# Two-layer MetaFormer: convolution token mixing and top-2 expert feed-forward

A Trainium2 kernel in raw Bass, and a series of changes to it. Each change is traced through the code, then its result is given.

The kernel takes 4608 tokens as 36 tiles of 128 through two layers; each layer mixes tokens by convolution, gates them, sorts them by expert pair and runs 99 expert units. PE, ACT, DVE, Pool and SP each run one hand-written stream, and counting semaphores alone order them. Eight PSUM banks are shared under many names: `banks[0]` serves `bank_mean`, `bank_count` and `bank_xt`, while `banks[4]` and `banks[5]` serve `bank_tp`, `bank_h` and layer 0's `bank_w1`. SBUF slabs are shared as well; during routing the DVE scratch `tmp` and later the one-hot table `onehot_lo` are both views of `slab_b`. In the expert loop PE computes `hidden` and `output`, ACT applies `gelu` and `high`, and DVE runs `low` and `add_y` with rings of two to four slots.

## The inputs

The reference program's inputs, by name, type and shape:

~~~text
x: float32 [8, 128, 24, 24]
L0_conv_wdw: float32 [4, 32, 1, 3, 3]
L0_conv_bdw: float32 [4, 32]
L0_conv_gdw: float32 [4, 32]
L0_conv_bedw: float32 [4, 32]
L0_conv_mdw: float32 [4, 32]
L0_conv_vdw: float32 [4, 32]
L0_conv_ws: float32 [4, 4, 1, 1]
L0_conv_bs: float32 [4]
L0_conv_gs: float32 [4]
L0_conv_bes: float32 [4]
L0_conv_ms: float32 [4]
L0_conv_vs: float32 [4]
L0_conv_wo: float32 [128, 128, 1, 1]
L0_conv_bo: float32 [128]
L0_conv_go: float32 [128]
L0_conv_beo: float32 [128]
L0_conv_mo: float32 [128]
L0_conv_vo: float32 [128]
L0_ffn_gate_w: float32 [128, 8]
L0_ffn_gate_b: float32 [8]
L0_ffn_w1: float32 [8, 128, 512]
L0_ffn_b1: float32 [8, 512]
L0_ffn_w2: float32 [8, 512, 128]
L0_ffn_b2: float32 [8, 128]
L1_conv_conv_w: float32 [128, 8, 3, 3]
L1_conv_bn1_gamma: float32 [128]
L1_conv_bn1_beta: float32 [128]
L1_conv_bn2_gamma: float32 [128]
L1_conv_bn2_beta: float32 [128]
L1_conv_prelu_a: float32 [128]
L1_ffn_gate_w: float32 [128, 8]
L1_ffn_gate_b: float32 [8]
L1_ffn_w1: float32 [8, 128, 512]
L1_ffn_b1: float32 [8, 512]
L1_ffn_w2: float32 [8, 512, 128]
L1_ffn_b2: float32 [8, 128]
~~~

## The kernel

This version passes the check below. Parts that the changes do not touch are left out, as marked.

~~~python
from contextlib import ExitStack
import concourse.bass as bass
from concourse import mybir
F32 = mybir.dt.float32
F16 = mybir.dt.float16
BF16 = mybir.dt.bfloat16
I32 = mybir.dt.int32
ALU = mybir.AluOpType
ACT = mybir.ActivationFunctionType
AX = mybir.AxisListType
P = 128
B, C, H, W = 8, 128, 24, 24
HW = H * W
T = B * HW
NT = T // P
E, F, TOPK = 8, 512, 2
FC = F // P
CQ = C // 4
RATES = (1, 6, 12, 18)
CONV_GROUPS = 16
GI = C // CONV_GROUPS
CH = HW // 2
NCH = T // CH
RH = H // 2
HALF = B // 4
NBATCH = 4
TB = NT // NBATCH
GT = 3
NGRP = NT // GT
GPB = TB // GT
CPB = NCH // NBATCH
ROWW = C + E
LAND = 6
NCLS = E * (E - 1) // 2
COL0 = [sum(E - 1 - i for i in range(a)) for a in range(E - 1)]
UNITS = TOPK * NT + NCLS - 1
NU = UNITS + 1
EH = E // 2
B1K = 40
XS, WS_, HS = 64.0, 64.0, 16.0
LN_EPS_T, LN_EPS_C, BN_EPS = 1e-5, 1e-6, 1e-5
HP, WP = H + 2, W + 2
def metaformer_kernel(nc, t, out):
# ... lines 44 to 46 left out
    with ExitStack() as ctx:
        def sb(name, shape, dt):
            return ctx.enter_context(nc.sbuf_tensor(name, shape, dt))
        def sem(name):
            return ctx.enter_context(nc.semaphore(name))
        ctx.enter_context(nc.allow_non_contiguous_dma(reason="small parameter tables"))
        routed = [nc.dram_tensor(f"routed{l}", (T, ROWW), F32).ap() for l in range(2)]
        expert_out = [nc.dram_tensor(f"expert_out{l}", (T, C), F32).ap() for l in range(2)]
# ... lines 55 to 100 left out
        NA = NT * P // 2
        NB = NT * NT
# ... lines 103 to 139 left out
        tab_a = sb("tab_a", [1, NU], I32)
        block_mean = sb("block_mean", [P, P], F32)
        all_mean = sb("all_mean", [P, P], F32)
        mix = sb("mix", [P, P], F32)
# ... lines 144 to 159 left out
        code = sb("code", [P, TOPK, NT], F32)
        small = sb("small", [P, 16], F32)
        bn_sums = sb("bn_sums", [P, NCH, 6], F32)
        bn1 = sb("bn1", [P, 4], F32)
        bn2 = sb("bn2", [P, 12], F32)
        banks = [ctx.enter_context(nc.psum_tensor(f"bank{i}", [P, 512], F32)) for i in range(8)]
        bank_mean = bank_z = (banks[0], banks[1])
        bank_var = bank_tp = (banks[4], banks[5])
        bank_dw = bank_o = bank_conv = (banks[2], banks[3])
        bank_tn = (banks[0], banks[1])
        bank_prep = banks[2]
        bank_cw = (banks[4], banks[5], banks[0])
        bank_count, bank_within = (banks[0], banks[1]), (banks[2], banks[3])
        bank_inv = banks[7][:, 288:288 + 2 * NT]
        bank_unit = banks[6][:, 288:288 + 2 * NU]
        bank_start = banks[6][:, 288 + 2 * NU:288 + 2 * NU + E]
        bank_w1 = ([banks[k] for k in (7, 6, 4, 5, 4, 5, 4, 5)], [banks[k] for k in (6, 7, 2, 3)])
        bank_xt, bank_y = (banks[0], banks[1]), (banks[2], banks[3])
        bank_h = (banks[4], banks[5], banks[6], banks[7])
        consts = sem("consts"); mean_blocks = sem("mean_blocks"); mask_ready = sem("mask_ready")
        class_const = sem("class_const"); fold_const = sem("fold_const")
        par_ready = sem("par_ready"); diag_ready = sem("diag_ready")
        ld_par = sem("ld_par"); ld_branch = sem("ld_branch"); ld_wdw = sem("ld_wdw")
        ld_ws = sem("ld_ws"); ld_wo = sem("ld_wo"); ld_conv = sem("ld_conv"); ld_gate = sem("ld_gate")
        ld_xic = [sem(f"ld_xic{h}") for h in range(HALF)]
        ld_x = sem("ld_x")
        bias_zero = sem("bias_zero"); ld_b1 = sem("ld_b1"); ld_b2 = sem("ld_b2"); b1_high = sem("b1_high")
        bias_ready = sem("bias_ready"); pick_ready = sem("pick_ready")
        ld_w = [[sem(f"ld_w{k}_{l}") for k in (1, 2)] for l in range(2)]
        w1_ready = [sem(f"w1_ready{l}") for l in range(2)]
        w1hi_ready = [sem(f"w1hi_ready{l}") for l in range(2)]
        w1lo_ready = [sem(f"w1lo_ready{l}") for l in range(2)]
# ... lines 192 to 207 left out
        tstd = [sem(f"tstd{l}") for l in range(2)]
        lg_shift = [sem(f"lg_shift{l}") for l in range(2)]
        lg_exp = [sem(f"lg_exp{l}") for l in range(2)]
        class_ready = [sem(f"class_ready{l}") for l in range(2)]
# ... lines 212 to 214 left out
        xhi_ready = [sem(f"xhi_ready{l}") for l in range(2)]
        rows_ready = [sem(f"rows_ready{l}") for l in range(2)]
        rows_stored = [[sem(f"rows_stored{l}_{n}") for n in range(2)] for l in range(2)]
        onehot_ready = [sem(f"onehot_ready{l}") for l in range(2)]
# ... lines 219 to 233 left out
        y_ready = [sem(f"y_ready{l}") for l in range(2)]
        acc_done = [sem(f"acc_done{l}") for l in range(2)]
        scattered = sem("scattered")
        ld_y = [sem(f"ld_y{n}") for n in range(NBATCH)]
# ... lines 238 to 246 left out
        ENG = mybir.EngineType
# ... lines 248 to 253 left out
        BEHIND = 22
        N_FOLD = 4
        N_CLASS = 1 + 2 * (E - 1)
        N_CONSTS = 29
        N_BRANCH, N_PAR = 5 + 5, 5 + 5
        N_SETUP = 1 + 2 + 9
        W2_PIECES = 16
        N_PE = (1, 2)
        BN_ORDER = ((0, 1, 2, 3), (0, 2, 3, 1))
        def normed(h, g):
            before = h * (4 + N_PE[0])
            return before + sum(2 if m < N_PE[h] else 1 for m in BN_ORDER[h][:BN_ORDER[h].index(g) + 1])
        def tile_of(u):
            return min(u // TOPK, NT - 1)
        block = ctx.enter_context(nc.Block())
        @block.sync
        def _(sp):
# ... lines 271 to 299 left out
            def store_rows(l, n):
                sp.wait_ge(rows_ready[l], n + 1)
                sp.dma_start(routed[l][n * TB * P:(n + 1) * TB * P, :].rearrange("(t p) w -> p t w", p=P),
                             rows[:, n % 2]).then_inc(rows_stored[l][n % 2], 16)
# ... lines 304 to 331 left out
        def _(pool):
            count = [0]
            def const(ins):
                ins.then_inc(consts, 1)
                count[0] += 1
            pool.memset(block_mean[:], 0.0).then_inc(mean_blocks, 1)
            for b in range(4):
                pool.wait_ge(mean_blocks, 1 + b)
                pool.memset(block_mean[CQ * b:CQ * b + CQ, CQ * b:CQ * b + CQ], 1.0 / C).then_inc(mean_blocks, 1)
            pool.wait_ge(mean_blocks, 5)
            pool.memset(b1_stage, 0.0).then_inc(bias_zero, 1)
            pool.memset(b2_stage, 0.0).then_inc(bias_zero, 1)
# ... lines 344 to 407 left out
            def pick_table():
                pool.memset(gates[:], 0.0).then_inc(pick_ready, 1)
                pool.tensor_tensor(pick3[:], identb[:, 0:E], identb[:, 32:32 + E], ALU.add).then_inc(pick_ready, 1)
                pool.wait_ge(pick_ready, 2)
                pool.tensor_tensor(pick3[:], pick3[:], identb[:, 64:64 + E], ALU.add).then_inc(pick_ready, 1)
                pool.wait_ge(pick_ready, 3)
                pool.tensor_copy(pick3x[:].rearrange("p (e m) -> p e m", e=E),
                                 pick3[:].unsqueeze(2).to_broadcast([P, E, P])).then_inc(pick_ready, 1)
            def experts(l):
                def gather(i):
                    if i >= LAND:
                        pool.wait_ge(xt_copied[l], i - LAND + 1)
                    pool.indirect_dma_start(land[:, i % LAND, :], None, routed[l],
                                            bass.IndirectOffsetOnAxis(ap=inv[:, i:i + 1], axis=0))\
                        .then_inc(gathered[i % LAND], 16)
                def scatter(m):
                    pool.wait_ge(acc_done[l], min(TOPK * (m + 1) + NCLS - 1, UNITS))
                    pool.indirect_dma_start(expert_out[l], bass.IndirectOffsetOnAxis(ap=inv[:, m:m + 1], axis=0),
                                            acc[:, m * P:(m + 1) * P], None).then_inc(scattered, 16)
                pool.wait_ge(tp_ready[l], NGRP)
                pool.wait_ge(inv_ready, l + 1)
                for n in range(2):
                    pool.wait_ge(rows_stored[l][n], 32)
                for i in range(NT):
                    gather(i)
                    pool.memset(acc[:, i * P:(i + 1) * P], 0.0).then_inc(acc_zero, 1)
                    if i >= BEHIND:
                        scatter(i - BEHIND)
                for m in range(NT - BEHIND, NT):
                    scatter(m)
# ... lines 438 to 445 left out
        def _(sc):
# ... lines 447 to 455 left out
            def split_b1(l):
                sc.wait_ge(ld_b1, 64)
                nc.scalar.activation(b1h[:, l], b1_stage[:, l], ACT.Copy, scale=WS_).then_inc(b1_high, 1)
            def prepare_0():
                sc.wait_ge(setup_var, 1)
                nc.scalar.activation(fold[:, 8:15], fold[:, 0:7], ACT.Sqrt).then_inc(setup_sqrt, 1)
                sc.wait_ge(prep_t, 3)
                nc.scalar.activation(wo_t[:], banks[3][:, 0:P], ACT.Copy).then_inc(setup_act, 1)
                sc.wait_ge(ld_conv, 16)
                nc.scalar.activation(convw_sign.rearrange("p (i t) -> p i t", t=9), convw, ACT.Sign)\
                  .then_inc(setup_act, 1)
# ... lines 467 to 472 left out
            def norm_half(h):
                for q in (2 * h, 2 * h + 1):
                    c0 = (q % 2) * CH
                    sc.wait_ge(centred, q + 1)
                    nc.scalar.activation(sq[:, :, c0:c0 + CH], xic[:, :, h, c0:c0 + CH], ACT.Square)\
                      .then_inc(sq_ready, 1)
            def norm_half_end(h):
                for q in (2 * h, 2 * h + 1):
                    sc.wait_ge(vare_ready, q + 1)
                    nc.scalar.activation(std[:, q, :], std[:, q, :], ACT.Sqrt).then_inc(std_ready, 1)
            def bn(h, g):
                if h == 0:
# ... lines 485 to 520 left out
            def root(l):
                sc.wait_ge(tvar[l], 1)
                nc.scalar.activation(rstd[:], rstd[:], ACT.Sqrt, scale=1.0 / (XS * XS)).then_inc(tstd[l], 1)
            def exps(l):
                sc.wait_ge(lg_shift[l], 1)
                nc.scalar.activation(expd, logit, ACT.Exp).then_inc(lg_exp[l], 1)
            def xn_rows(l, n):
                sc.wait_ge(tok_scale[l], 1)
                if n >= 2:
                    sc.wait_ge(rows_ready[l], n - 1)
                for j in range(TB * n, TB * n + TB):
                    ins = nc.scalar.activation(xnf[n % 2][:, j % TB, :], tok[:, j, 0:C], ACT.Identity,
# ... lines 533 to 574 left out
            def w1_high(l, q):
                sc.wait_ge(w1_ready[l], q + 1)
                nc.scalar.activation(w1hi[l][q // 2][:, q % 2 * F:(q % 2 + 1) * F], bank_w1[l][q % len(bank_w1[l])][:], ACT.Copy)\
                    .then_inc(w1hi_ready[l], 1)
            def experts(l):
                def gelu(u):
                    sc.wait_ge(h_ready[l], u + 1)
                    if u >= 3:
                        sc.wait_ge(hlo_ready[l], u - 2)
                    nc.scalar.activation(ring_h[:, u % 3, :], bank_h[u % 4][:], ACT.Gelu, scale=1.0 / (XS * WS_))\
                        .then_inc(gelu_ready[l], 1)
                def high(u):
                    sc.wait_ge(gelu_ready[l], u + 1)
                    if u >= 3:
                        sc.wait_ge(y_ready[l], u - 2)
                    nc.scalar.activation(ring_hhi[:, u % 3, :], ring_h[:, u % 3, :], ACT.Copy, scale=HS)\
                        .then_inc(hhi_ready[l], 1)
                gelu(0)
                for u in range(UNITS):
                    if u + 1 < UNITS:
                        gelu(u + 1)
                    high(u)
                    if l == 0 and u % 4 == 3 and u // 4 - 2 in range(W2_PIECES):
                        w2_high_1(u // 4 - 2)
            def norm_tokens():
                for n in range(NBATCH):
                    sc.wait_ge(var1, n + 1)
                    at = rstd[:, TB * n:TB * n + TB]
                    nc.scalar.activation(at, at, ACT.Sqrt).then_inc(std1, 1)
                    sc.wait_ge(scale1, n + 1)
                    for j in range(TB):
# ... lines 606 to 617 left out
                sc.wait_ge(bn_var, 1)
                nc.scalar.activation(bn1[:, 2:3], bn1[:, 2:3], ACT.Sqrt).then_inc(bn_std, 1)
                sc.wait_ge(signs_zero, 1)
                sc.wait_ge(bn1_ready, 1)
# ... lines 622 to 624 left out
                                         ACT.Sign, bias=bn1[:, 3:4], scale=bn1[:, 2:3]).then_inc(signs_ready, 1)
                for j in range(NCH):
                    sc.wait_ge(conv_ready, j + 1)
                    nc.scalar.activation(slab_b[:, j * CH:(j + 1) * CH], bank_conv[j % 2][:, 0:CH], ACT.Copy)\
                      .then_inc(conv_copied, 1)
                sc.wait_ge(bn_var, 2)
                nc.scalar.activation(bn2[:, 2:3], bn2[:, 2:3], ACT.Sqrt).then_inc(bn_std, 1)
            def prelu_batch(n):
                cols = slice(CPB * n * CH, CPB * (n + 1) * CH)
                sc.wait_ge(u_ready, n + 1)
                nc.scalar.activation(slab_c[:, cols], slab_c[:, cols], ACT.Relu, bias=bn2[:, 3:4])\
                  .then_inc(relu_ready, 1)
                sc.wait_ge(relu_ready, n + 1)
                nc.scalar.activation(slab_c[:, cols], slab_c[:, cols], ACT.Identity, bias=bn2[:, 6:7],
                                     scale=bn2[:, 5:6]).then_inc(prelu_ready, 1)
            split_b1(0)
            norm_half(0)
            norm_half_end(0)
            norm_half(1)
            prepare_0()
            norm_half_end(1)
            for q in (0, 1):
                w1_high(0, q)
            split_b1(1)
            bn(0, 0)
            w2_high_0()
            for g in BN_ORDER[0][1:]:
                bn(0, g)
            for g in BN_ORDER[1]:
                bn(1, g)
            mix_batch(0)
# ... lines 656 to 681 left out
        def _(v):
            chain = [0]
            def link(ins):
                chain[0] += 1
                ins.then_inc(dve, 1)
                v.wait_ge(dve, chain[0])
            def mark(ins):
                chain[0] += 1
                ins.then_inc(dve, 1)
                return chain[0]
            TT, TS, STT = v.tensor_tensor, v.tensor_scalar, v.scalar_tensor_tensor
            nw = GI * 9
            def fold_variances():
# ... lines 695 to 701 left out
                link(v.bn_aggr(small[:, 6:8], small[:, 0:6]))
                TS(fold[:, 6:7], small[:, 7:8], nw / (nw - 1.0), None, ALU.mult).then_inc(setup_var, 1)
            def diagonals(g):
                v.wait_ge(consts, N_CONSTS)
                v.wait_ge(ld_wdw, 64)
                for k in range(9):
                    TS(diag[g][k], ident[:], wdw[:, g, k:k + 1], None, ALU.mult).then_inc(diag_ready, 1)
# ... lines 709 to 713 left out
                def col(a, w):
                    return par[:, a:a + w]
# ... lines 716 to 725 left out
            def prepare_0():
                v.wait_ge(ld_gate, 64)
                for l in range(2):
                    STT(out=turned[l][:, C:ROWW], in0=gate_w[l][:], scalar=1.0 / XS,
                        in1=bank_prep[:, 2 * P + l * E:2 * P + (l + 1) * E], op0=ALU.mult, op1=ALU.subtract)\
                        .then_inc(setup_dve, 1)
                v.wait_ge(ld_ws, 64)
                link(v.tensor_reduce(convw_abs[:, 0:CQ], ident[:].rearrange("p (g c) -> p c g", g=4), AX.X, ALU.add))
                TT(mix[:].rearrange("p (c o) -> p c o", o=4), convw_abs[:, 0:CQ].unsqueeze(2).to_broadcast([P, CQ, 4]),
                   ws_b[:].unsqueeze(1).to_broadcast([P, CQ, 4]), ALU.mult).then_inc(setup_dve, 1)
            def b1_low(l):
                v.wait_ge(b1_high, l + 1)
                low = slice(32, 32 + E)
                STT(out=b1h[low, l], in0=b1_stage[low, l], scalar=WS_, in1=b1h[low, l], op0=ALU.mult, op1=ALU.subtract)\
                    .then_inc(bias_ready, 1)
# ... lines 741 to 765 left out
            def xic_q(q):
                return xic[:, :, q // 2, (q % 2) * CH:(q % 2) * CH + CH]
            def centre(q):
                v.wait_ge(mean_ready, q + 1)
                TT(xic_q(q), xic_q(q), bank_mean[q % 2][:, 0:CH].unsqueeze(1).to_broadcast([P, 4, CH]), ALU.subtract)\
                    .then_inc(centred, 1)
            def variance(q):
                v.wait_ge(var_ready, q + 1)
                TS(std[:, q, :], bank_var[q % 2][:, 0:CH], LN_EPS_C, None, ALU.add).then_inc(vare_ready, 1)
            def divide(q):
                v.wait_ge(std_ready, q + 1)
                link(v.reciprocal(std[:, q, :], std[:, q, :]))
                v.wait_ge(sq_ready, q + 1)
                TT(xic_q(q), xic_q(q), std[:, q, :].unsqueeze(1).to_broadcast([P, 4, CH]), ALU.mult).then_inc(xn_ready, 1)
# ... lines 780 to 800 left out
            def add_batch(n):
                cols = slice(CPB * n * CH, CPB * (n + 1) * CH)
                v.wait_ge(ld_x, 64)
                v.wait_ge(or_ready, CPB * (n + 1))
                TT(slab_a[:, cols], slab_a[:, cols], orelu[n % 2][:], ALU.add).then_inc(stream[0], 1)
# ... lines 806 to 814 left out
            def batch_stats(l, n):
                token_stats(range(TB * n, TB * n + TB), tok_ready[l])
            over_e = lambda a: a.unsqueeze(2).to_broadcast([P, a.shape[1], E])
            over_t = lambda a: a.unsqueeze(1).to_broadcast([P, NT, E])
            def pick_pairs(l):
# ... lines 820 to 826 left out
                link(v.tensor_reduce(top[:], logit, AX.X, ALU.max))
                TT(logit, logit, over_e(top[:]), ALU.subtract).then_inc(lg_shift[l], 1)
                v.wait_ge(lg_shift[l], 1)
                link(STT(out=tmp, in0=logit, scalar=0.0, in1=over_t(rev[:]), op0=ALU.is_equal, op1=ALU.mult))
                link(v.tensor_reduce(code[:, 0, :], tmp, AX.X, ALU.max))
# ... lines 832 to 842 left out
            def pair_gates(l):
# ... lines 844 to 848 left out
                link(TT(tmp, tmp, expd, ALU.mult))
            def finish_rows(l, n):
                tiles = slice(TB * n, TB * n + TB)
                r = rows[:, n % 2]
                v.wait_ge(xhi_ready[l], n + 1)
                STT(out=r[:, :, C:ROWW], in0=tmp[:, tiles], scalar=1.0 / (WS_ * HS), in1=over_e(red[:, tiles]),
                    op0=ALU.mult, op1=ALU.mult)
                TT(r[:, :, C // 2:C].bitcast(F16), xnf[n % 2], r[:, :, 0:C // 2].bitcast(F16), ALU.subtract)\
                    .then_inc(rows_ready[l], 1)
            def route(l):
                if l == 0:
# ... lines 860 to 873 left out
                pair_gates(l)
                finish_rows(l, 0)
                if l == 0:
                    for q in (2, 3):
                        w1_low(0, q)
                rank_tokens(l)
                finish_rows(l, 1)
                sort_tokens(l)
            def pair_codes():
# ... lines 883 to 888 left out
            def rank_tokens(l):
                v.wait_ge(rank_ready[l], 1)
                nh = NCLS // 2 * NT
                one = onesf[:, 0:1].to_broadcast([P, nh])
                for k in range(2):
                    at = NT + k * nh
                    before = 0.0 if k == 0 else class_end[:, at - 1:at]
                    link(v.tensor_tensor_scan(class_end[:, at:at + nh], one, bank_count[k][:, 0:nh], before,
                                              ALU.mult, ALU.add))
                v.wait_ge(rank_ready[l], 2)
                for k in range(2):
                    m = mark(TT(class_pos[:, k * nh:(k + 1) * nh], class_end[:, NT + k * nh:NT + (k + 1) * nh],
                                bank_within[k][:, 0:nh], ALU.add))
                v.wait_ge(dve, m)
                link(TT(class_pos, class_pos, cls[:].rearrange("p c t -> p (c t)"), ALU.mult))
                link(v.tensor_reduce(rank[:], class_pos.rearrange("p (c t) -> p t c", c=NCLS), AX.X, ALU.add))
            def sort_tokens(l):
# ... lines 906 to 913 left out
                link(TT(hit, numbers.unsqueeze(1).to_broadcast(all_t), rank_hi[:].unsqueeze(2).to_broadcast(all_t),
                        ALU.is_equal))
                TT(onehot_hi[:, :, 0, :], hit, numbers.unsqueeze(2).to_broadcast(all_t), ALU.mult)
                TS(onehot_hi[:, :, 1, :], hit, part[:, 0:1], None, ALU.mult)
                if l == 0:
                    for q in (4, 5):
                        w1_low(0, q)
                finish_rows(l, 2)
                finish_rows(l, 3)
                v.wait_ge(rows_ready[l], NBATCH)
                for q in range(NBATCH):
                    some = [P, TB, P]
                    TT(onehot_lo[:, TB * q:TB * q + TB, :], iota[:].unsqueeze(1).to_broadcast(some),
                       rank[:, TB * q:TB * q + TB].unsqueeze(2).to_broadcast(some), ALU.is_equal)\
                        .then_inc(onehot_ready[l], 1)
                pres, incl, start = present[:, 0], present[:, 1], present[:, 2, 0:1]
                uidx, last = present[:, 3], present[:, 2, 1:2]
                over = work[:, E * NCLS:E * NCLS + NCLS]
                link(TS(over, ends, tile_at[:, 0:1], None, ALU.is_gt))
                link(STT(out=over, in0=begins, scalar=tile_at[:, 1:2], in1=over, op0=ALU.is_lt, op1=ALU.mult))
                big = work[:, 0:E * NCLS].rearrange("p (e c) -> p e c", e=E)
                link(TT(big, in_class[:].rearrange("p (e c) -> p e c", e=E),
                        over.unsqueeze(1).to_broadcast([P, E, NCLS]), ALU.mult))
                link(v.tensor_reduce(pres, big, AX.X, ALU.max))
                v.tensor_copy(present_bf[:], pres).then_inc(present_ready, 1)
                link(v.tensor_tensor_scan(incl, onesf[:, 0:E], pres, 0.0, ALU.mult, ALU.add))
                v.wait_ge(inverse_done, l + 1)
                link(v.tensor_copy(rank_hi[:], bank_inv[:, 0:NT]))
                STT(out=inv[:], in0=rank_hi[:], scalar=float(P), in1=bank_inv[:, NT:2 * NT], op0=ALU.mult,
                    op1=ALU.add).then_inc(inv_ready, 1)
                if l == 0:
                    for q in (6, 7):
                        w1_low(0, q)
                v.wait_ge(start_done, l + 1)
                link(v.tensor_reduce(start, bank_start, AX.X, ALU.add))
# ... lines 949 to 963 left out
                TS(tab_g[:], unit_row[:, 1, :], float(NT * E), None, ALU.min).then_inc(table_ready, 1)
            def w1_low(l, q):
                v.wait_ge(w1hi_ready[l], q + 1)
                half = slice(q % 2 * F, (q % 2 + 1) * F)
                STT(out=w1lo[l][q // 2][:, half], in0=bank_w1[l][q % len(bank_w1[l])][:], scalar=1.0, in1=w1hi[l][q // 2][:, half],
                    op0=ALU.mult, op1=ALU.subtract).then_inc(w1lo_ready[l], 1)
            def w2_low_0(c):
# ... lines 971 to 983 left out
            def experts(l):
                def copy_xt(i):
                    v.wait_ge(xt_ready[l], i + 1)
                    v.tensor_copy(gates[:, i * E:(i + 1) * E], land[:, i % LAND, C:ROWW])
                    v.tensor_copy(xt[:, i * 2 * P:(i + 1) * 2 * P], bank_xt[i % 2][:].bitcast(F16)[:, 0:2 * P])\
                        .then_inc(xt_copied[l], 1)
                def low(u):
                    v.wait_ge(hhi_ready[l], u + 1)
                    STT(out=ring_hlo[:, u % 3, :], in0=ring_h[:, u % 3, :], scalar=HS, in1=ring_hhi[:, u % 3, :],
                        op0=ALU.mult, op1=ALU.subtract).then_inc(hlo_ready[l], 1)
                def add_y(u, g, a):
                    v.wait_ge(y_ready[l], u + 1)
                    v.wait_ge(acc_zero, NT * l + tile_of(u) + 1)
                    if u > 0:
                        v.wait_ge(acc_done[l], u)
                    at = acc[:, bass.ds(a, P)]
                    STT(out=at, in0=bank_y[u % 2][:, 0:C], scalar=gates[:, bass.ds(g, 1)], in1=at, op0=ALU.mult,
                        op1=ALU.add).then_inc(acc_done[l], 1)
                v.wait_ge(table_ready, 4 * (l + 1))
                for i in range(3):
                    copy_xt(i)
                low(0)
                for u in range(UNITS):
                    if u % 4 == 0:
                        g = table_values(ENG.DVE, tab_g, u, NT * E)
                        a = table_values(ENG.DVE, tab_a, u, (NT - 1) * P)
                    if u % 2 == 0 and u // 2 + 3 < NT:
                        copy_xt(u // 2 + 3)
                    if u + 1 < UNITS:
                        low(u + 1)
                    add_y(u, g[u % 4], a[u % 4])
                    if l == 0 and u % 4 == 1 and u // 4 - 3 in range(W2_PIECES):
                        w2_low_1(u // 4 - 3)
                    if l == 0 and u == 84:
                        prepare_1()
            def sum_batch(l, n):
                tiles = slice(n * TB, (n + 1) * TB)
                v.wait_ge(ld_y[n], 16 * (l + 1))
                TT(tok[:, tiles, 0:C], tok[:, tiles, 0:C], tok_c[:, tiles, :], ALU.add).then_inc(sum_ready[l], 1)
# ... lines 1023 to 1097 left out
            for q in (0, 1):
                w1_low(0, q)
            pair_codes()
            route(0)
            experts(0)
            for q in range(E):
                w1_low(1, q)
            norm_tokens()
            v.wait_ge(bn2_ready, 1)
            for n in range(NBATCH):
                prelu_batch(n)
            route(1)
            experts(1)
            for n in range(NBATCH):
                sum_batch(1, n)
        @block.tensor
        def _(pe):
            mm, tr = nc.tensor.matmul, nc.tensor.transpose
            def prepare_0():
                pe.wait_ge(consts, N_CONSTS)
                pe.wait_ge(ld_branch, 16 * N_BRANCH)
                pe.wait_ge(ld_par, 16 * N_PAR)
                tr(bank_prep[:, 0:35], par_rows[0:35, :], ident[0:35, 0:35]).then_inc(prep_t, 1)
                pe.wait_ge(ld_wo, 16)
                tr(banks[3][:, 0:P], wo_raw, ident[:]).then_inc(prep_t, 1)
                pe.wait_ge(ld_gate, 64)
                for l in range(2):
                    ins = mm(bank_prep[:, 2 * P + l * E:2 * P + (l + 1) * E], all_mean[:], gate_w[l][:],
                             start=True, stop=True)
                ins.then_inc(prep_t, 1)
            def prepare_1():
                pe.wait_ge(setup_dve, N_SETUP)
                for k in range(3):
                    for m in range(3):
                        ins = tr(bank_cw[k][:].bitcast(BF16)[:, m * P:(m + 1) * P], convw_full[3 * k + m],
                                 identb[:])
                    ins.then_inc(convw_tp, 1)
            def mean(q):
                if q % 2 == 0:
                    pe.wait_ge(ld_xic[q // 2], 16 * 4)
                if q == 0:
                    pe.wait_ge(mean_blocks, 5)
                if q >= 2:
                    pe.wait_ge(centred, q - 1)
                c0 = (q % 2) * CH
                for g in range(4):
                    ins = mm(bank_mean[q % 2][:, 0:CH], block_mean[:], xic[:, g, q // 2, c0:c0 + CH],
                             start=(g == 0), stop=(g == 3))
                ins.then_inc(mean_ready, 1)
            def variance(q):
                c0 = (q % 2) * CH
                pe.wait_ge(sq_ready, q + 1)
                if q >= 2:
                    pe.wait_ge(vare_ready, q - 1)
                for g in range(4):
                    ins = mm(bank_var[q % 2][:, 0:CH], block_mean[:], sq[:, g, c0:c0 + CH],
                             start=(g == 0), stop=(g == 3))
                ins.then_inc(var_ready, 1)
            def taps(h, g):
                pe.wait_ge(xn_ready, 2 * h + 2)
                pe.wait_ge(diag_ready, 9 * (g + 1))
                for r in range(2):
# ... lines 1160 to 1170 left out
                    for n, (k, dy, dx, y0, y1, x0, x1) in enumerate(inside):
                        xv = xic[:, g, h, :].rearrange("p (y x) -> p y x", x=W)[:, y0 + dy:y1 + dy, x0 + dx:x1 + dx]
                        yv = bank_dw[r][:, 0:CH].rearrange("p (y x) -> p y x", x=W)[:, y0 - RH * r:y1 - RH * r, x0:x1]
                        ins = mm(yv, diag[g][k], xv, start=(n == 0), stop=(n == len(inside) - 1))
                    ins.then_inc(dw_ready, 1)
            def mix_batch(n):
                def z(j):
# ... lines 1178 to 1181 left out
                    if j == 0:
                        pe.wait_ge(centred, 4)
                    mm(bank_z[j % 2][:, 0:CH], mix[:], ycm[:, b, r * CH:r * CH + CH], start=True, stop=True)\
                        .then_inc(z_ready, 1)
                def o(j):
                    pe.wait_ge(zr_ready, j + 1)
                    if j >= 2:
                        pe.wait_ge(or_ready, j - 1)
                    pe.wait_ge(bn_ready, normed(1, N_PE[1] - 1))
                    mm(bank_o[j % 2][:, 0:CH], wo_t[:], zrelu[j % 2], start=True, stop=True)\
                        .then_inc(o_ready, 1)
                z(CPB * n)
# ... lines 1194 to 1197 left out
            def transpose_batch(l, n):
                pe.wait_ge(stream[l], n + 1)
                if l == 1:
                    pe.wait_ge(prelu_ready, n + 1)
                for u in range(GPB * n, GPB * n + GPB):
                    if u >= 2:
                        pe.wait_ge(tok_ready[l], u - 1)
                    for m in range(GT):
                        cols = slice((u * GT + m) * P, (u * GT + m + 1) * P)
                        tv = bank_tp[u % 2][:, m * ROWW:(m + 1) * ROWW]
                        ins = mm(tv, slab_a[:, cols], turned[l][:], start=True, stop=(l == 0))
                        if l == 1:
                            ins = mm(tv, slab_c[:, cols], turned[l][:], start=False, stop=True)
                    ins.then_inc(tp_ready[l], 1)
            def rank_tokens(l):
                pe.wait_ge(class_ready[l], 2)
                nh = NCLS // 2 * NT
                for stat, to in ((onesb, bank_count), (upto, bank_within)):
                    for k in range(2):
                        ins = mm(to[k][:, 0:nh], stat[:], cls[:].rearrange("p c t -> p (c t)")[:, k * nh:(k + 1) * nh],
                                 start=True, stop=True)
                    ins.then_inc(rank_ready[l], 1)
            def fold_w1(l, q):
                c, h = divmod(q, 2)
                if q == 0:
                    pe.wait_ge(fold_const, N_FOLD)
                    pe.wait_ge(bias_ready, (1, 3)[l])
                    pe.wait_ge(ld_w[l][0], 16 * (E, 1)[l])
                if l == 0 and q in (2, 3):
                    pe.wait_ge(tok_ready[0], NGRP)
                if q >= 4:
                    pe.wait_ge(w1lo_ready[l], q - 1 if l == 0 else q - 3)
                bank = bank_w1[l][q % len(bank_w1[l])]
                if l == 0:
                    src = w1_stage[q]
                else:
                    src = slab_d[:, 0:E * F].rearrange("p (e c f) -> p e c f", e=E, c=FC)[:, EH * h:EH * h + EH, c, :]
                mm(bank[:], fold64[:], src, start=True, stop=False)
                for j in range(EH):
                    e = EH * h + j
                    ins = mm(bank[:, j * P:(j + 1) * P], pick[:, e:e + 1].to_broadcast([B1K, P]),
                             b1h[:, l, c * P:(c + 1) * P], start=False, stop=(j == EH - 1))
                ins.then_inc(w1_ready[l], 1)
            def invert(l):
                for i in range(NT):
                    if i % TB == 0:
                        pe.wait_ge(onehot_ready[l], i // TB + 1)
                    ins = mm(bank_inv, onehot_lo[:, i, :], onehot_hi[:, i].rearrange("p k m -> p (k m)"),
                             start=(i == 0), stop=(i == NT - 1))
                ins.then_inc(inverse_done, 1)
                pe.wait_ge(present_ready, l + 1)
                mm(bank_start, earlier[:], present_bf[:], start=True, stop=True).then_inc(start_done, 1)
                pe.wait_ge(unit_ready, l + 1)
                for e in range(1, E):
                    mm(bank_unit[:, 0:NU], onesb[:], unit_eq[:, e, :], start=(e == 1), stop=(e == E - 1))
                mm(bank_unit[:, NU:2 * NU], onesb[:], unit_gt, start=True, stop=True).then_inc(unit_done, 1)
            def experts(l):
                def turn(i):
                    pe.wait_ge(gathered[i % LAND], 16 * (l * (NT // LAND) + i // LAND + 1))
                    if i >= 2:
                        pe.wait_ge(xt_copied[l], i - 1)
                    for k in range(2):
                        ins = tr(bank_xt[i % 2][:].bitcast(F16)[:, k * P:(k + 1) * P],
                                 land[:, i % LAND, k * C // 2:(k + 1) * C // 2].bitcast(F16), ident16[:])
                    ins.then_inc(xt_ready[l], 1)
                def hidden(u):
                    xhi, xlo = xt[:, bass.ds(x_of[u], P)], xt[:, bass.ds(x_of[u] + P, P)]
                    hi = [w[:, bass.ds(e_of[u], P)] for w in w1hi[l]]
# ... lines 1266 to 1268 left out
                    for w in hi + lo:
                        pe.lower_ap(w, for_matmul_weights=True)
                    pe.wait_ge(xt_copied[l], tile_of(u) + 1)
                    if u >= 4:
                        pe.wait_ge(gelu_ready[l], u - 3)
                    for c in range(FC):
                        hv = bank_h[u % 4][:, c * P:(c + 1) * P]
                        mm(hv, hi[c], xhi, start=True, stop=False)
                        mm(hv, hi[c], xlo, start=False, stop=False)
                        ins = mm(hv, lo[c], xhi, start=False, stop=True)
                    ins.then_inc(h_ready[l], 1)
                def output(u):
                    bias = pick3x[:, bass.ds(e_of[u], P)]
                    hi = [w[:, bass.ds(e_of[u], C)] for w in w2hi[l]]
                    lo = [w[:, bass.ds(e_of[u], C)] for w in w2lo[l]]
                    pe.lower_ap(bias, for_matmul_weights=True)
                    for w in hi + lo:
                        pe.lower_ap(w)
                    if u >= 2:
                        pe.wait_ge(acc_done[l], u - 1)
                    yv = bank_y[u % 2][:, 0:C]
                    mm(yv, bias, b2s[:, l], start=True, stop=False)
                    pe.wait_ge(hhi_ready[l], u + 1)
                    for c in range(FC):
                        h = ring_hhi[:, u % 3, c * P:(c + 1) * P]
                        mm(yv, h, hi[c], start=False, stop=False)
                        mm(yv, h, lo[c], start=False, stop=False)
                    pe.wait_ge(hlo_ready[l], u + 1)
                    for c in range(FC):
                        ins = mm(yv, ring_hlo[:, u % 3, c * P:(c + 1) * P], hi[c], start=False, stop=(c == FC - 1))
                    ins.then_inc(y_ready[l], 1)
                e_of, x_of = {}, {}
                def units(u):
                    for k, (e, x) in enumerate(zip(table_values(ENG.PE, tab_e, u, (E - 1) * P),
                                                   table_values(ENG.PE, tab_x, u, (NT - 1) * 2 * P))):
                        e_of[u + k], x_of[u + k] = e, x
# ... lines 1305 to 1311 left out
                for u in range(3):
                    hidden(u)
                for u in range(UNITS):
                    if u % 2 == 0 and u // 2 + 3 < NT:
                        turn(u // 2 + 3)
                    if u + 3 < UNITS:
                        if (u + 3) % 4 == 0:
                            units(u + 3)
                        hidden(u + 3)
                    output(u)
            def norm_tokens():
                for u in range(NGRP):
                    n = u // GPB
                    pe.wait_ge(sum_ready[0], n + 1)
                    if u == 0:
                        pe.wait_ge(acc_done[0], UNITS)
                    if u >= 2:
                        pe.wait_ge(tp1_copied, 2 * u - 3)
# ... lines 1330 to 1333 left out
                    if u >= 2:
                        pe.wait_ge(tp1_copied, 2 * u - 2)
                    for m in range(GT):
                        ins = tr(bank_tn[u % 2][:, m * P:(m + 1) * P], tok_b[:, u * GT + m, :], ident[:])
                    ins.then_inc(tp1_ready, 1)
                for j in range(NCH):
                    b, r = j // 2, j % 2
                    pe.wait_ge(signs_ready, b + 1)
                    if j >= 2:
                        pe.wait_ge(conv_copied, j - 1)
                    for k in range(9):
                        ky, kx = k // 3, k % 3
                        ins = mm(bank_conv[j % 2][:, 0:CH].rearrange("p (y x) -> p y x", x=W), convw_t[:, k, :],
                                 signs[:, b, RH * r + ky:RH * r + ky + RH, kx:kx + W], start=(k == 0), stop=(k == 8))
                    ins.then_inc(conv_ready, 1)
            mean(0)
            mean(1)
            variance(0)
            variance(1)
            mean(2)
            mean(3)
            prepare_0()
            for q in (0, 1):
                fold_w1(0, q)
            variance(2)
            variance(3)
            pe.wait_ge(setup_dve, 2)
            pe.wait_ge(setup_act, 1)
            taps(0, 0)
            taps(1, 0)
            taps(1, 1)
# ... lines 1365 to 1382 left out
            invert(0)
            pe.wait_ge(w1lo_ready[0], E)
            experts(0)
            pe.wait_ge(acc_done[0], UNITS)
            prepare_1()
            for q in range(E):
                fold_w1(1, q)
            pe.wait_ge(w1lo_ready[1], E)
            pe.wait_ge(setup_act, 5)
            norm_tokens()
            for n in range(NBATCH):
                transpose_batch(1, n)
            rank_tokens(1)
            invert(1)
            experts(1)
            for u in range(NGRP):
                pe.wait_ge(sum_ready[1], u // GPB + 1)
                if u >= 2:
                    pe.wait_ge(out_ready, u - 1)
                if u == 0:
                    pe.wait_ge(acc_done[1], UNITS)
                for m in range(GT):
                    ins = tr(bank_tp[u % 2][:, m * P:(m + 1) * P], tok[:, u * GT + m, 0:C], ident[:])
                ins.then_inc(tpo_ready, 1)
_INS = ["x",
        *("L0_conv_" + n for n in ("wdw", "bdw", "gdw", "bedw", "mdw", "vdw", "ws", "bs", "gs", "bes", "ms", "vs",
                                   "wo", "bo", "go", "beo", "mo", "vo")),
        *("L0_ffn_" + n for n in ("gate_w", "gate_b", "w1", "b1", "w2", "b2")),
        *("L1_conv_" + n for n in ("conv_w", "bn1_gamma", "bn1_beta", "bn2_gamma", "bn2_beta", "prelu_a")),
        *("L1_ffn_" + n for n in ("gate_w", "gate_b", "w1", "b1", "w2", "b2"))]
def kernel(**inputs):
    import numpy as _np
    import concourse.bacc as _bacc
    from concourse import mybir as _mybir
    from concourse.bass_utils import run_bass_kernel_spmd as _run
    nc = _bacc.Bacc("TRN2", target_bir_lowering=False, num_devices=1)
    arrays, args = {}, {}
    for name in _INS:
        a = _np.ascontiguousarray(inputs[name])
        arrays[f"in_{name}_dram"] = a
        args[name] = nc.dram_tensor(f"in_{name}_dram", a.shape, _mybir.dt.from_np(a.dtype), kind="ExternalInput").ap()
    out = nc.dram_tensor("out_0_dram", (B, C, H, W), F32, kind="ExternalOutput").ap()
# ... lines 1425 to 1428 left out
~~~

## The check

Each version is built for the chip and then run in the instruction-level simulator with its race detector on. The run must end, and the outputs must be finite and agree with the reference within bounds. A version can fail by a data race (a PSUM bank conflict among them), a semaphore race, a deadlock, NaN or inf, wrong values, a read of memory that it has not written, or a refusal by the build. The simulator fills memory that was never written with NaN and refuses most reads of bytes that still belong to an earlier tile.

## Change 1, to the kernel above

~~~diff
--- before.py
+++ after.py
@@ -637,6 +637,8 @@
                 sc.wait_ge(relu_ready, n + 1)
                 nc.scalar.activation(slab_c[:, cols], slab_c[:, cols], ACT.Identity, bias=bn2[:, 6:7],
                                      scale=bn2[:, 5:6]).then_inc(prelu_ready, 1)
+            sc.wait_ge(mean_blocks, 5)
+            nc.scalar.activation(small[:, 15:16], block_mean[:, 0:1], ACT.Sqrt)
             split_b1(0)
             norm_half(0)
             norm_half_end(0)
@@ -1113,6 +1115,9 @@
         @block.tensor
         def _(pe):
             mm, tr = nc.tensor.matmul, nc.tensor.transpose
+            def keep_busy(bank, n, like):
+                for _ in range(n):
+                    mm(bank[:, 0:P], like, like, start=True, stop=True)
             def prepare_0():
                 pe.wait_ge(consts, N_CONSTS)
                 pe.wait_ge(ld_branch, 16 * N_BRANCH)
@@ -1210,6 +1215,8 @@
                             ins = mm(tv, slab_c[:, cols], turned[l][:], start=False, stop=True)
                     ins.then_inc(tp_ready[l], 1)
             def rank_tokens(l):
+                pe.wait_ge(lg_shift[l], 1)
+                keep_busy(banks[6], 40, identb[:])
                 pe.wait_ge(class_ready[l], 2)
                 nh = NCLS // 2 * NT
                 for stat, to in ((onesb, bank_count), (upto, bank_within)):
@@ -1239,14 +1246,19 @@
                              b1h[:, l, c * P:(c + 1) * P], start=False, stop=(j == EH - 1))
                 ins.then_inc(w1_ready[l], 1)
             def invert(l):
+                pe.wait_ge(rows_ready[l], NBATCH)
+                keep_busy(banks[0], 12, identb[:])
                 for i in range(NT):
                     if i % TB == 0:
+                        if i:
+                            keep_busy(banks[0], 6, identb[:])
                         pe.wait_ge(onehot_ready[l], i // TB + 1)
                     ins = mm(bank_inv, onehot_lo[:, i, :], onehot_hi[:, i].rearrange("p k m -> p (k m)"),
                              start=(i == 0), stop=(i == NT - 1))
                 ins.then_inc(inverse_done, 1)
                 pe.wait_ge(present_ready, l + 1)
                 mm(bank_start, earlier[:], present_bf[:], start=True, stop=True).then_inc(start_done, 1)
+                keep_busy(banks[0], 40, identb[:])
                 pe.wait_ge(unit_ready, l + 1)
                 for e in range(1, E):
                     mm(bank_unit[:, 0:NU], onesb[:], unit_eq[:, e, :], start=(e == 1), stop=(e == E - 1))
@@ -1346,6 +1358,8 @@
                         ins = mm(bank_conv[j % 2][:, 0:CH].rearrange("p (y x) -> p y x", x=W), convw_t[:, k, :],
                                  signs[:, b, RH * r + ky:RH * r + ky + RH, kx:kx + W], start=(k == 0), stop=(k == 8))
                     ins.then_inc(conv_ready, 1)
+            pe.wait_ge(mean_blocks, 5)
+            keep_busy(banks[6], 16, block_mean[:])
             mean(0)
             mean(1)
             variance(0)
@@ -1395,6 +1409,8 @@
             rank_tokens(1)
             invert(1)
             experts(1)
+            pe.wait_ge(acc_done[1], UNITS)
+            keep_busy(banks[6], 80, identb[:])
             for u in range(NGRP):
                 pe.wait_ge(sum_ready[1], u // GPB + 1)
                 if u >= 2:
~~~

Untracked dummy matmuls from a new `keep_busy` are issued into `banks[0]` and `banks[6]` at several points of the PE stream, some behind added waits, and ACT gains an early `Sqrt` into `small[:, 15:16]`. Two things are to be checked: whether every earlier reader of `banks[0]` and `banks[6]` has finished before `keep_busy` writes there, and whether each added wait is met without later PE work.

The first sixteen matmuls into `banks[6]` open the PE stream. In `rank_tokens(0)` that bank's last reader is `w1_low(0, 1)`, behind `w1hi_ready[0]` at 2; it stands ahead of `route(0)`, where DVE raises `lg_shift[0]`, and the Trainium skill's PSUM page makes VectorE strict FIFO. For layer 1, PE has passed `acc_done[0]` at 99 and `w1lo_ready[1]` at 8. The last eighty follow `acc_done[1]` at 99, which needs `gelu(98)`. In `banks[0]`, the linked scans of `bank_count` precede `finish_rows(l, 3)`, the fourth `rows_ready[l]`. Every earlier reader is finished.

Pool alone raises `mean_blocks` five times. `pair_gates` uses `expd`, which ACT writes after `lg_shift[l]`, and DVE awaits `rank_ready[l]`, and `inverse_done` and `start_done` at `l + 1`, only after `pair_gates(l)`. `v.wait_ge(rows_ready[l], NBATCH)` already precedes the first `onehot_ready[l]` that `invert` awaits. `acc_done[1]` needs outputs 0 to 98, all issued in `experts(1)`. No added wait depends on later PE work.

Verdict: it passes the check.

Result: the version passed the check.

## Change 2, to the kernel above

~~~diff
--- before.py
+++ after.py
@@ -173,7 +173,7 @@
         bank_inv = banks[7][:, 288:288 + 2 * NT]
         bank_unit = banks[6][:, 288:288 + 2 * NU]
         bank_start = banks[6][:, 288 + 2 * NU:288 + 2 * NU + E]
-        bank_w1 = ([banks[k] for k in (7, 6, 4, 5, 4, 5, 4, 5)], [banks[k] for k in (6, 7, 2, 3)])
+        bank_w1 = ([banks[k] for k in (7, 6)], [banks[k] for k in (6, 7, 2, 3)])
         bank_xt, bank_y = (banks[0], banks[1]), (banks[2], banks[3])
         bank_h = (banks[4], banks[5], banks[6], banks[7])
         consts = sem("consts"); mean_blocks = sem("mean_blocks"); mask_ready = sem("mask_ready")
~~~

The layer-0 list in `bank_w1` shrinks from eight entries over four banks to two, so all eight `fold_w1(0, q)` results alternate between `banks[7]` and `banks[6]`. Two things are to be checked: whether `fold_w1(0, q)` for `q` 2 and 3 writes only after `w1_low(0, q - 2)` has read the bank, and whether `w1_low(0, 6)` and `w1_low(0, 7)` read before `invert(0)` writes `bank_inv` and `bank_unit`.

For `q` 2 and 3 `fold_w1` waits for `tok_ready[0]` at 12, a count that names no `w1_low` and is raised by calls in lines left out. From `q` 4 the wait is `w1lo_ready[0]` at `q - 1`, which covers `w1_low(0, q - 2)`, the previous user of the same entry in a list of two. Reuse is covered from `q` 4 on; the last use of each bank remains.

`q` 6 now lands in `banks[7]`. All eight folds precede `invert(0)`, since the next PE line waits for `w1lo_ready[0]` at 8. The first matmul of `invert(0)` into `bank_inv`, columns 288:360 of `banks[7]`, waits for `onehot_ready[0]` at 1. Before raising it DVE has run `w1_low` for `q` 0 to 5, whose highest demand is `w1hi_ready[0]` at 6. `w1_high(0, 6)` gives the seventh.

By the printed waits that ACT read of `banks[7]` and the PE write are unordered, which the Trainium skill's PSUM page calls a collision. `w1_low(0, 6)` is a second fault: it sits behind `inverse_done` and reads 72 overwritten columns, after the first clash.

Verdict: it fails with a data race.

Result: the version failed with a data race.

~~~text
PsumBankConflict: PSUM bank conflict (core 0): PE WRITE(bank7) and the earlier Activation READ(bank7) both use PSUM bank 7, partitions 0-31, and nothing orders them: the earlier instruction is Activation instruction #135 and engine PE is only synchronized with Activation instructions through #134. Two engines may not access one 2048-byte PSUM bank within the same 32-partition quadrant at the same time, reads included and whether or not their bytes overlap (here partitions 0-127 on Activation and 0-127 on PE): the bank is one single-ported RAM per partition and the hardware does not arbitrate. On trn2 the NEFF runs to completion and NRT reports TRAINIUM_NC_ERROR_TYPE_PSUM_COLLISION (NRT_EXEC_COMPLETED_WITH_ERR, code 1004), a colliding read can return corrupted data and a colliding Activation or DVE write is mostly dropped; measured for every pairing of a PE write, an Activation read or write and a DVE read or write in one block, clean across quadrants and across banks. Order the two with a semaphore wait, or put them on different banks. (neuron-cc's scheduler fences such pairs, in a pass concourse does not run; Tile serializes the accesses to each PSUM bank.)
[cut]
~~~

## Change 3, on top of change 1

~~~diff
--- before.py
+++ after.py
@@ -1215,8 +1215,6 @@
                             ins = mm(tv, slab_c[:, cols], turned[l][:], start=False, stop=True)
                     ins.then_inc(tp_ready[l], 1)
             def rank_tokens(l):
-                pe.wait_ge(lg_shift[l], 1)
-                keep_busy(banks[6], 40, identb[:])
                 pe.wait_ge(class_ready[l], 2)
                 nh = NCLS // 2 * NT
                 for stat, to in ((onesb, bank_count), (upto, bank_within)):
@@ -1246,12 +1244,8 @@
                              b1h[:, l, c * P:(c + 1) * P], start=False, stop=(j == EH - 1))
                 ins.then_inc(w1_ready[l], 1)
             def invert(l):
-                pe.wait_ge(rows_ready[l], NBATCH)
-                keep_busy(banks[0], 12, identb[:])
                 for i in range(NT):
                     if i % TB == 0:
-                        if i:
-                            keep_busy(banks[0], 6, identb[:])
                         pe.wait_ge(onehot_ready[l], i // TB + 1)
                     ins = mm(bank_inv, onehot_lo[:, i, :], onehot_hi[:, i].rearrange("p k m -> p (k m)"),
                              start=(i == 0), stop=(i == NT - 1))
@@ -1415,8 +1409,6 @@
                 pe.wait_ge(sum_ready[1], u // GPB + 1)
                 if u >= 2:
                     pe.wait_ge(out_ready, u - 1)
-                if u == 0:
-                    pe.wait_ge(acc_done[1], UNITS)
                 for m in range(GT):
                     ins = tr(bank_tp[u % 2][:, m * P:(m + 1) * P], tok[:, u * GT + m, 0:C], ident[:])
                 ins.then_inc(tpo_ready, 1)
~~~

The `keep_busy` calls and their waits leave `rank_tokens` and the head and loop of `invert`, and the `acc_done[1]` wait leaves the final transpose loop. Two things are to be checked: whether `bank_count` in `banks[0]` has been read before the remaining `keep_busy` in `invert` writes there, and whether the last `bank_h` reads by `gelu` precede the final writes of `bank_tp`.

PE's `rank_tokens` fills 504 columns of `banks[0]` through `bank_count[0]`. DVE reads them with `tensor_tensor_scan` under `link`, which waits for that instruction to finish. In `route`, this precedes `sort_tokens(l)`, whose loop raises `onehot_ready[l]` four times. `invert` has waited for count 4 at `i` = 27, and for `present_ready`, when it reaches `keep_busy(banks[0], 40, identb[:])`. The read is over. `start=True` there clears bits of `banks[0]` only, while `bank_start` and `bank_unit` lie in `banks[6]`.

The final `bank_tp` uses `banks[4]` and `banks[5]`, which `gelu(96)` and `gelu(97)` read last among 99 units. Ahead of `keep_busy(banks[6], 80, identb[:])` the line `pe.wait_ge(acc_done[1], UNITS)` is kept, and it stands before the whole loop. Count 99 comes from `add_y(98)`, which needs `y_ready[1]` at 99; `output(98)` needs `hhi_ready[1]` at 99, and `high(98)` needs `gelu_ready[1]` at 99. All those bank reads end before `u == 0`; the deleted wait repeated a count already seen.

Verdict: it passes the check.

Result: the version passed the check.

## Change 4, to the kernel above

~~~diff
--- before.py
+++ after.py
@@ -926,6 +926,10 @@
                     TT(onehot_lo[:, TB * q:TB * q + TB, :], iota[:].unsqueeze(1).to_broadcast(some),
                        rank[:, TB * q:TB * q + TB].unsqueeze(2).to_broadcast(some), ALU.is_equal)\
                         .then_inc(onehot_ready[l], 1)
+                finish_rows(l, 3)
+                if l == 0:
+                    for q in (6, 7):
+                        w1_low(0, q)
                 pres, incl, start = present[:, 0], present[:, 1], present[:, 2, 0:1]
                 uidx, last = present[:, 3], present[:, 2, 1:2]
                 over = work[:, E * NCLS:E * NCLS + NCLS]
~~~

In `sort_tokens`, a further `finish_rows(l, 3)` and, for layer 0, a further `w1_low(0, q)` for `q` 6 and 7 are issued after the `onehot_lo` loop, the existing calls remaining. Two things are to be checked: whether no `store_rows` DMA is reading `rows[:, 1]` when `finish_rows` writes it, and whether `w1lo_ready[0]` reaching `E` still leaves banks and `w1lo` safe for `experts(0)`.

`store_rows(l, 3)` starts its DMA at `rows_ready[l]` = 4 and reads `rows[:, 1]`. The added `finish_rows(l, 3)` writes that half behind `xhi_ready[l]` at 4, which the first call already met; it awaits no `rows_stored[l][1]`. This write is unordered against the DMA.

`w1lo_ready[0]` now runs to 10, and PE's wait for `E` passes at 8. Both pairs of `w1_low` still stand in the DVE queue ahead of `copy_xt`, and `hidden(u)` waits for `xt_copied[l]`, so banks and `w1lo` hold.

An earlier fault lies in the inputs of the same added call. As the opening paragraph states, `tmp` and `onehot_lo` both lie in `slab_b`; `v.wait_ge(rows_ready[l], NBATCH)` ends the reads of `tmp` before the loop overwrites it. The added `STT` reads `tmp[:, tiles]` behind the `onehot_lo` writes with no wait for `onehot_ready[l]`. The Trainium skill's VectorE page says the drain makes no same-engine read-after-write safe. That read of `slab_b` races, before the `STT` stores into `rows`, and the gate products it wants are already overwritten.

Verdict: it fails with a data race.

Result: the version failed with a data race.

~~~text
RaceCondition: Single-core race (core 0)
READ(slab_b) without proper synchronization with prior op WRITE(slab_b) which is DVE instruction #248, but this READ is only synchronized with DVE instructions through #246.
Prior Instruction I-3067 : DVE TensorTensor out=[dt.bfloat16@slab_b_set+1152:[[9216, 128], [1, 1152]]] in=[dt.float32@iota_set:[[128, 128], [0, 9], [1, 128]], dt.float32@rank_set+9:[[36, 128], [1, 9], [0, 128]]] op=AluOpType.is_equal  update:S[onehot_ready0]++1
[cut]
~~~

## Change 5, on top of change 1

~~~diff
--- before.py
+++ after.py
@@ -1415,8 +1415,6 @@
                 pe.wait_ge(sum_ready[1], u // GPB + 1)
                 if u >= 2:
                     pe.wait_ge(out_ready, u - 1)
-                if u == 0:
-                    pe.wait_ge(acc_done[1], UNITS)
                 for m in range(GT):
                     ins = tr(bank_tp[u % 2][:, m * P:(m + 1) * P], tok[:, u * GT + m, 0:C], ident[:])
                 ins.then_inc(tpo_ready, 1)
~~~

The `acc_done[1]` wait at `u == 0` is removed from the final transpose loop, while the same wait ahead of the preceding `keep_busy(banks[6], 80, identb[:])` stays. Two things are to be checked: whether every `gelu` read of `bank_h` in `banks[4]` and `banks[5]` precedes the `bank_tp` transposes, and whether `sum_ready[1]` alone orders the `tok` writes of `sum_batch` before those transposes.

`bank_h` spans `banks[4]` to `banks[7]`, so `gelu(u)` reads `banks[4]` when `u % 4` is 0 and `banks[5]` when it is 1; the last such units of 99 are 96 and 97. After `experts(1)` PE still meets `pe.wait_ge(acc_done[1], UNITS)` ahead of `keep_busy(banks[6], 80, identb[:])`, and both stand before the transpose loop. The 99th `acc_done[1]` is `add_y(98)`, which awaits `y_ready[1]` at 99. `output(98)` awaits `hhi_ready[1]` at 99, and `high(98)` awaits `gelu_ready[1]` at 99. Every ACT read of the two banks is finished at `u == 0`.

`sum_batch(1, n)` writes `tok[:, tiles, 0:C]` for tiles `9n` to `9n + 8` and raises `sum_ready[1]` on that same `TT`. Group `u` transposes tiles `3u` to `3u + 2` after `sum_ready[1]` reaches `u // GPB + 1`, with `GPB` = 3. Groups 0 to 2 need count 1, and groups 9 to 11 need count 4, exactly the batch that holds their tiles. The removed line named `acc_done[1]` and carried none of this order.

Verdict: it passes the check.

Result: the version passed the check.

## Change 6, to the kernel above

~~~diff
--- before.py
+++ after.py
@@ -1113,6 +1113,9 @@
         @block.tensor
         def _(pe):
             mm, tr = nc.tensor.matmul, nc.tensor.transpose
+            def keep_busy(bank, n, like):
+                for _ in range(n):
+                    mm(bank[:, 0:P], like, like, start=True, stop=True)
             def prepare_0():
                 pe.wait_ge(consts, N_CONSTS)
                 pe.wait_ge(ld_branch, 16 * N_BRANCH)
@@ -1239,8 +1242,12 @@
                              b1h[:, l, c * P:(c + 1) * P], start=False, stop=(j == EH - 1))
                 ins.then_inc(w1_ready[l], 1)
             def invert(l):
+                pe.wait_ge(rows_ready[l], NBATCH)
+                keep_busy(banks[0], 12, identb[:])
                 for i in range(NT):
                     if i % TB == 0:
+                        if i:
+                            keep_busy(banks[0], 6, identb[:])
                         pe.wait_ge(onehot_ready[l], i // TB + 1)
                     ins = mm(bank_inv, onehot_lo[:, i, :], onehot_hi[:, i].rearrange("p k m -> p (k m)"),
                              start=(i == 0), stop=(i == NT - 1))
~~~

`invert` gains a PE wait for `rows_ready[l]` to reach `NBATCH`, then dummy matmuls into `banks[0]`, with six more before each later `onehot_ready` wait. Two things are to be checked: whether the `bank_count` reads in `rank_tokens` of the vector engine are finished when `keep_busy` writes `banks[0]`, and whether `rows_ready[l]` can reach `NBATCH` without any PE instruction issued after that wait.

In `rank_tokens` DVE scans `bank_count[0]`, which is `banks[0]`, and each scan is under `link`, which waits until that instruction has finished. `route` calls `rank_tokens(l)` before `finish_rows(l, 1)`, and `sort_tokens(l)` then runs `finish_rows(l, 2)` and `finish_rows(l, 3)`. Each `finish_rows` raises `rows_ready[l]` once, so count 4 follows the scans. The first 12 dummy matmuls come after that count, and six more come at `i` = 9, 18 and 27. All 30 write `banks[0]` after its reads. The open accumulation of `bank_inv` lies in `banks[7]`; `start=True` clears only the bits of the bank it writes.

DVE itself executes `v.wait_ge(rows_ready[l], NBATCH)` before the `onehot_lo` loop, and that loop makes the first increment of `onehot_ready[l]`. `invert` already had to wait for `onehot_ready[l]` at 1 before its first `bank_inv` matmul, with no PE instruction of `invert` in front. `rows_ready[l]` at 4 is a precondition of that older wait, so the new wait asks for nothing that the PE stream did not already await at this point.

Verdict: it passes the check.

Result: the version passed the check.

## Change 7, to the kernel above

~~~diff
--- before.py
+++ after.py
@@ -1399,8 +1399,6 @@
                 pe.wait_ge(sum_ready[1], u // GPB + 1)
                 if u >= 2:
                     pe.wait_ge(out_ready, u - 1)
-                if u == 0:
-                    pe.wait_ge(acc_done[1], UNITS)
                 for m in range(GT):
                     ins = tr(bank_tp[u % 2][:, m * P:(m + 1) * P], tok[:, u * GT + m, 0:C], ident[:])
                 ins.then_inc(tpo_ready, 1)
~~~

The PE wait for `acc_done[1]` to reach `UNITS`, made at `u == 0` of the final transpose loop, is removed, leaving `sum_ready[1]` and `out_ready` as that loop's waits. Two things are to be checked: whether every `gelu` read of `bank_h` in `banks[4]` and `banks[5]` precedes the `bank_tp` transposes, and whether `sum_ready[1]` orders the `tok` writes of `sum_batch` before those transposes read them.

`bank_tp` is `banks[4]` and `banks[5]`, which are `bank_h[0]` and `bank_h[1]`. Among 99 units `gelu(96)` and `gelu(97)` read them last. Inside `experts(1)` PE's own `output(98)` executes `pe.wait_ge(hhi_ready[l], u + 1)` for count 99. ACT raises that in `high(98)`, behind `sc.wait_ge(gelu_ready[l], u + 1)` at 99, so 99 `gelu` calls have completed by then. The transposes come later in the PE stream, and `acc_done[1]` is not needed to place them after those reads.

`sum_batch(1, n)` writes tiles `9n` to `9n + 8` of `tok` and raises `sum_ready[1]` on the writing `TT` itself. Group `u` reads tiles `3u` to `3u + 2` behind `pe.wait_ge(sum_ready[1], u // GPB + 1)`; with `GPB` = 3, groups 0 to 2 take count 1 and groups 9 to 11 take count 4. Each transpose reads finished tiles. Reuse of the two `bank_tp` slots stays under `out_ready` at `u - 1`, from `u` = 2 on.

Verdict: it passes the check.

Result: the version passed the check.
